# A change to a kernel

A Trainium2 kernel in Tile. Each change is traced through the code before it is run; then its result is given, and at the end why.

## The inputs

The reference program's inputs, by name, type and shape:

~~~text
x: float32 [4, 1024, 256]
ctx_1024: float32 [4, 77, 256]
L0_xattn_Wq: float32 [256, 1024]
L0_xattn_bq: float32 [1024]
L0_xattn_Wk: float32 [256, 1024]
L0_xattn_bk: float32 [1024]
L0_xattn_Wv: float32 [256, 1024]
L0_xattn_bv: float32 [1024]
L0_xattn_Wo: float32 [1024, 256]
L0_xattn_bo: float32 [256]
L0_xattn_gamma: float32 [256]
L0_xattn_beta: float32 [256]
L0_ffn_Wg: float32 [256, 32]
L0_ffn_W1: float32 [32, 256, 128]
L0_ffn_W2: float32 [32, 128, 256]
L0_ffn_W3: float32 [32, 256, 128]
L0_ffn_Ws1: float32 [256, 256]
L0_ffn_Ws2: float32 [256, 256]
L0_ffn_Ws3: float32 [256, 256]
~~~

## The kernel

This version passes the check below. Parts that the changes do not touch are left out, as marked.

~~~python
from contextlib import ExitStack, contextmanager
import concourse.bass as bass
import concourse.tile as tile
from concourse import mybir
from concourse.bass import ds
from concourse.masks import make_identity, make_upper_triangular
from concourse._compat import with_exitstack
F32 = mybir.dt.float32
I32 = mybir.dt.int32
U32 = mybir.dt.uint32
AF = mybir.ActivationFunctionType
ALU = mybir.AluOpType
AX = mybir.AxisListType
P = 128
NE = 32
NOSYNC = mybir.DependencyInfo(mybir.DependencyClass.NoSync, mybir.DependencyReason.DATA)
SYNC = mybir.DependencyInfo(mybir.DependencyClass.Sync, mybir.DependencyReason.DATA)
TOPK = 4
LINES = 33
PLACES = LINES * P
AUX = 16
@with_exitstack
# ... lines 23 to 45 left out
):
    nc = tc.nc
    T, D = x.shape
    B, SK, _ = cx.shape
    HD = Wq.shape[1]
    NH, DH = 16, 64
    NM = HD // P
    KC = D // P
    TB = 512
    NB = T // TB
    NC = TB // P
    HS = Ws1.shape[1]
    H = W1.shape[2]
    CAP = 4 * T * TOPK // NE
    NJ = T * TOPK // P + NE
    NA, BA = 64, 6
    NM_ = T * TOPK // P
    RG = 8
    assert BA * TB * TOPK - NE * (P - 1) > (NA - 1) * P
    ROW = D + AUX
    IDX, CODE, WGT, OFF = D, D + TOPK, D + 2 * TOPK, D + 3 * TOPK
    NK = NC * TOPK
    KEYS = NH * SK
    KT = (KEYS + P - 1) // P
    GROUPS = ((0, 6), (6, 11), (11, 16))
    const = ctx.enter_context(tc.tile_pool(name="const", bufs=1))
    dram = ctx.enter_context(tc.tile_pool(name="dram", bufs=1, space=bass.MemoryType.DRAM))
    ps = ctx.enter_context(tc.tile_pool(name="ps", bufs=8, space=bass.MemoryType.PSUM))
    xr = dram.tile([NE * PLACES + P, ROW], F32, tag="xr", name="xr")
    ys = dram.tile([T * TOPK + NJ * P, D], F32, tag="ys", name="ys")
    def bank(name):
        return ps.tile([P, 512], F32, tag="bank", name=name)
    ident = const.tile([P, P], F32, name="ident")
    make_identity(nc, ident)
    tri = const.tile([P, P], F32, name="tri")
    make_upper_triangular(nc, tri, diag=False)
    ones = const.tile([P, P], F32, name="ones")
    nc.gpsimd.memset(ones, 1.0)
    tri_in = const.tile([NE, NE], F32, name="tri_in")
    make_upper_triangular(nc, tri_in, diag=True)
    neg_half = const.tile([P, NC], F32, name="neg_half")
    nc.gpsimd.memset(neg_half, -0.5)
    iota_e = const.tile([P, NE], F32, name="iota_e")
    nc.gpsimd.iota(iota_e, [[1, NE]], base=0, channel_multiplier=0, allow_small_or_imprecise_dtypes=True)
    iota_j = const.tile([P, NJ], F32, name="iota_j")
    nc.gpsimd.iota(iota_j, [[1, NJ]], base=0, channel_multiplier=0, allow_small_or_imprecise_dtypes=True)
    iota_c = const.tile([P, T * TOPK // P], F32, name="iota_c")
# ... lines 93 to 99 left out
    iota_p = const.tile([P, 1], F32, name="iota_p")
    nc.gpsimd.iota(iota_p, [[0, 1]], base=0, channel_multiplier=1, allow_small_or_imprecise_dtypes=True)
    first_e = const.tile([NE, 1], F32, name="first_e")
# ... lines 103 to 109 left out
    y0 = [const.tile([P, NC, D], F32, name=f"y0_{b}") for b in range(NB)]
# ... lines 111 to 114 left out
    behind = const.tile([P, NJ], F32, name="behind")
# ... lines 116 to 122 left out
    xnd = dram.tile([NB, P, KC, TB], F32, tag="xnd", name="xnd")
    scatters, early, sents = [], [], []
    late_stack, att_stack, bw_stack = ExitStack(), ExitStack(), ExitStack()
    shx = ctx.enter_context(tc.tile_pool(name="shx", bufs=1))
    rt = ctx.enter_context(tc.tile_pool(name="rt", bufs=3, side="right"))
    sm = ctx.enter_context(tc.tile_pool(name="sm", bufs=4, side="right"))
    late = late_stack.enter_context(tc.tile_pool(name="late", bufs=1, side="right"))
    bw = bw_stack.enter_context(tc.tile_pool(name="bw", bufs=1, reuse_waits="tile"))
    gamma_b = late.tile([P, D], F32, name="gamma_b")
    beta_b = late.tile([P, D], F32, name="beta_b")
    wg = late.tile([P, KC, NE], F32, name="wg")
    EW = KC * 2 * H + D
    SEQ = KC * KEYS + KT * D
    we = bw.tile([P, NE * EW], F32, name="we")
# ... lines 137 to 140 left out
    def load_experts(e0, e1, part):
        if part < 4:
            k, i = part // 2, part % 2
            src = (W1, W3)[i][e0:e1, k * P : (k + 1) * P, :].rearrange("e p h -> p e h")
            nc.sync.dma_start(experts[:, e0:e1, (2 * k + i) * H : (2 * k + i + 1) * H], src)
        else:
            nc.sync.dma_start(experts[:, e0:e1, KC * 2 * H :], W2[e0:e1].rearrange("e h d -> h e d"))
    parts, e0 = {}, 0
    for b in range(B):
# ... lines 150 to 155 left out
    def load(blk):
        nc.sync.dma_start(y0[blk], x[blk * TB : (blk + 1) * TB, :].rearrange("(c p) d -> p c d", p=P))
        return y0[blk]
    def halves(b, k):
        f = KC * HD // 2 // k
        return [y0[b + i].rearrange("p c d -> p (c d)").rearrange("p (k f) -> p k f", f=f) for i in range(2)]
    with tc.tile_pool(name="prep", bufs=1) as prep:
        c_sb = prep.tile([P, NM, D], F32, tag="cw", name="c_sb")[:SK, :B, :]
        nc.sync.dma_start(c_sb, cx.rearrange("b s d -> s b d"))
        wv = halves(1, 1)
        for k in range(KC):
            nc.scalar.dma_start(wv[k][:, 0, :], Wv[k * P : (k + 1) * P, :])
        bv_s = prep.tile([P, NM], F32, name="bv_s")
        nc.sync.dma_start(bv_s, bv.rearrange("o (m p) -> p (o m)", p=P))
        bk_s = prep.tile([P, NM], F32, name="bk_s")
        nc.scalar.dma_start(bk_s, bk)
        bq_s = prep.tile([P, NM], F32, name="bq_s")
        nc.scalar.dma_start(bq_s, bq)
        bo_s = prep.tile([P, KC], F32, name="bo_s")
        nc.sync.dma_start(bo_s, bo.rearrange("(k p) -> p k", p=P))
        wo = halves(3, NM // 2)
        for i in range(2):
            nc.sync.dma_start(wo[i], Wo[i * HD // 2 : (i + 1) * HD // 2, :].rearrange("(m p) f -> p m f", p=P))
        wk = halves(5, 1)
        for k in range(KC):
            nc.scalar.dma_start(wk[k][:, 0, :], Wk[k * P : (k + 1) * P, :])
        xt_0 = load(0)
        wq = prep.tile([P, KC, HD], F32, name="wq")
        nc.sync.dma_start(wq, Wq.rearrange("(k p) f -> p k f", p=P))
        nc.scalar.dma_start(beta_b, beta.partition_broadcast(P))
        nc.scalar.dma_start(gamma_b, gamma.partition_broadcast(P))
        nc.scalar.dma_start(wg, Wg.rearrange("(k p) e -> p k e", p=P))
        cT = prep.tile([P, KC, B * SK], F32, name="cT")
# ... lines 189 to 195 left out
        def headed(w, bias, name):
            dst = prep.tile([P, NM, B * SK], F32, tag="kv", name=name)
# ... lines 198 to 214 left out
        vT = headed(wv, bv_s, "vT")
        def products(left, right, name):
            for m in range(NM):
                for k in range(KC):
                    for j in range(2):
# ... lines 220 to 222 left out
                        nc.tensor.matmul(
                            pm[:, : B * SK],
                            left[m // 4][r, m % 4, k * P : (k + 1) * P],
                            right[r, m, :],
                            start=True,
# ... lines 228 to 252 left out
        wqT = prep.tile([P, NM, D], F32, tag="cw", name="wqT")
# ... lines 254 to 275 left out
    wkp = att_stack.enter_context(tc.tile_pool(name="wkp", bufs=2))
    lt2 = late_stack.enter_context(tc.tile_pool(name="late2", bufs=1, side="right"))
    runs = {}
    @contextmanager
    def as_written():
        block = nc.cur_bb.bb
        if block is not runs.get(None):
            runs.clear()
            runs[None] = block
        n0 = len(block.instructions)
        yield
        assert nc.cur_bb.bb is block
        kinds = {i.name: "row" for i in scatters} | {i.name: "result" for i in sents}
        for i in block.instructions[n0:]:
            kind = kinds.get(i.name)
            before, run, of = runs.get(i.engine, ([], [], None))
            if kind is None or kind != of:
                before, run = run, []
            for name in before:
                tc.add_manual_dep(i, name, NOSYNC, reason="as written")
            runs[i.engine] = before, run + [i.name], kind
    def rstd_of(mv, eps, name):
        ve = sm.tile([P, NC], F32, tag="ve", name=f"ve_{name}")
        nc.gpsimd.tensor_scalar_add(ve, mv[:, :, 1], eps)
        rs = sm.tile([P, NC], F32, tag="rs", name=f"rs_{name}")
        nc.gpsimd.tensor_tensor(rs, ve, neg_half, ALU.pow)
        return rs
    def stats(mv, c, src, name):
        st = sm.tile([P, nc.vector.BN_STATS_DIM], F32, tag="st", name=f"st_{name}")
        nc.vector.bn_stats(st, src)
        nc.vector.bn_aggr(mv[:, c, :], st)
    def shift(mv, rs, name):
        sh = sm.tile([P, NC], F32, tag="sh", name=f"sh_{name}")
        nc.vector.scalar_tensor_tensor(sh, mv[:, :, 0], -1.0, rs, ALU.mult, ALU.mult)
        return sh
    def normal(dst, src, rs, sh, c):
        nc.scalar.activation(dst, src, AF.Identity, bias=sh[:, c : c + 1], scale=rs[:, c : c + 1])
    def means(name):
        return sm.tile([P, NC, 2], F32, tag="mv", name=f"mv_{name}", bufs=6)
    xts, qbs, qTs, mvs, probs, sums, pTs, xns, xnTs, lgs, ohs, tops, rows, hTs, pfs = ({} for _ in range(15))
    xts[0] = xt_0
    cums = {0: late.tile([P, NC, NE], F32, tag="cum", name="cum_0", bufs=2)}
    nc.gpsimd.memset(cums[0][:, 0, :], 0.0)
    NT = NB * NC
    sxs, sgs = {}, {}
    ws13 = shx.tile([P, KC, 2, HS], F32, name="ws13")
    ws2 = shx.tile([P, HS // P, D], F32, name="ws2")
    def measure_in(blk):
        mvs[blk, 1] = means(f"1_{blk}")
        for c in range(NC):
            stats(mvs[blk, 1], c, xts[blk][:, c, :], f"1_{blk}_{c}")
    def scale_in(blk):
        mv = mvs.pop((blk, 1))
        mvs[blk, 1] = mv, rstd_of(mv, 1e-5, f"1_{blk}")
    def norm_in(blk):
        xt = xts[blk]
        mv, rs = mvs.pop((blk, 1))
        sh = shift(mv, rs, f"1_{blk}")
        qb = late.tile([P, NC, D], F32, tag="qb", name=f"qb_{blk}", bufs=3)
        for c in range(NC):
            normal(qb[:, c, :], xt[:, c, :], rs, sh, c)
        qbs[blk] = qb
        mvs[blk] = means(f"2_{blk}")
    def keep(blk, c0, c1):
        for c in range(c0, c1):
            nc.vector.tensor_tensor(y0[blk][:, c, :], xts[blk][:, c, :], beta_b, ALU.add)
    def turn_in(blk):
        qb = qbs[blk]
        qT = wkp.tile([P, KC, TB], F32, tag="qT", name=f"qT_{blk}")
        for k in range(KC):
            pt = bank(f"pqT_{blk}_{k}")
            for c in range(NC):
                nc.tensor.transpose(pt[:, c * P : (c + 1) * P], qb[:, c, k * P : (k + 1) * P], ident)
            nc.scalar.copy(qT[:, k, :], pt)
        qTs[blk] = qT
    def bias_in(blk):
        nc.gpsimd.memset(qTs[blk][0:1, 0, :], 1.0)
    def scores(t, g):
        b, blk, o = t * P // (T // B), t // NC, t % NC * P
        h0, h1 = GROUPS[g]
        if g == 0:
            p = wkp.tile([P, NH, SK], F32, tag="p", name=f"p_{t}")
            su = sm.tile([P, NH], F32, tag="su", name=f"su_{t}", bufs=2)
            mx = sm.tile([P, NH], F32, tag="mx", name=f"mx_{t}", bufs=2)
# ... lines 360 to 373 left out
    def soften(t, g, sv):
        h0, h1 = GROUPS[g]
        su, mx = sums[t]
        for h in range(h0, h1):
            nc.scalar.activation(
                probs[t][:, h, :],
                sv[:, h - h0, :],
                AF.Exp,
                bias=mx[:, h : h + 1],
                accum_out=su[:, h : h + 1],
            )
    def invert(t):
        su, _ = sums[t]
        nc.vector.reciprocal(su, su)
    def divide(t):
        p, (su, _) = probs[t], sums.pop(t)
        for h0, h1 in GROUPS:
            nc.gpsimd.tensor_tensor(
                p[:, h0:h1, :],
                p[:, h0:h1, :],
                su[:, h0:h1].unsqueeze(2).to_broadcast([P, h1 - h0, SK]),
                ALU.mult,
            )
    def turn_p(t, i):
        p = probs[t].rearrange("p h s -> p (h s)")
        if i == 0:
            pTs[t] = wkp.tile([P, KT, P], F32, tag="pT", name=f"pT_{t}")
# ... lines 401 to 417 left out
    def output(t):
        b = t * P // (T // B)
        pT = pTs.pop(t)
        po = bank(f"po_{t}")
        for i in range(KT):
            n = min(P, KEYS - i * P)
            nc.tensor.matmul(
                po[:, :D], pT[:n, i, :], vo[b][:n, i, :], start=(i == 0), stop=(i == KT - 1)
            )
        return po
    def residual(t, po):
        blk, c = t // NC, t % NC
        qb = qbs[blk]
        nc.vector.tensor_tensor(qb[:, c, :], po[:, :D], qb[:, c, :], ALU.add)
        stats(mvs[blk], c, qb[:, c, :], f"2_{t}")
    def measure_out(blk, c0, c1):
        mv = mvs[blk]
        ve = sm.tile([P, NC], F32, tag="ve", name=f"ve_2_{blk}_{c0}")
        nc.gpsimd.tensor_scalar_add(ve[:, c0:c1], mv[:, c0:c1, 1], 1e-3)
        if c0 == 0:
            mvs[blk, 2] = sm.tile([P, NC], F32, tag="rs2", name=f"rs_2_{blk}", bufs=2)
        nc.gpsimd.tensor_tensor(mvs[blk, 2][:, c0:c1], ve[:, c0:c1], neg_half[:, c0:c1], ALU.pow)
    def settle(blk, c):
        y, qb = y0[blk], qbs[blk]
        mv, rs = mvs[blk], mvs[blk, 2]
        if c == 0:
            mvs[blk, 3] = means(f"3_{blk}")
        nc.vector.scalar_tensor_tensor(
            qb[:, c, :], qb[:, c, :], mv[:, c, 0:1], gamma_b, ALU.subtract, ALU.mult
        )
        nc.vector.scalar_tensor_tensor(
            y[:, c, :], qb[:, c, :], rs[:, c : c + 1], y[:, c, :], ALU.mult, ALU.add
        )
        stats(mvs[blk, 3], c, y[:, c, :], f"3_{blk}_{c}")
        if c == NC - 1:
            qbs.pop(blk), mvs.pop(blk), mvs.pop((blk, 2))
    def measure_ffn(blk):
        mv = mvs.pop((blk, 3))
        mvs[blk, 3] = mv, rstd_of(mv, 1e-5, f"3_{blk}")
    def norm_ffn(blk):
        y = y0[blk]
        mv3, rs3 = mvs.pop((blk, 3))
        sh = shift(mv3, rs3, f"3_{blk}")
        xn = rt.tile([P, NC, ROW], F32, tag="xn", name=f"xn_{blk}")
        for c in range(NC):
            normal(xn[:, c, :D], y[:, c, :], rs3, sh, c)
        xns[blk] = xn
    def turn_ffn(blk):
        xn = xns[blk]
        xnT = lt2.tile([P, KC, TB], F32, tag="xnT", name=f"xnT_{blk}", bufs=2)
# ... lines 468 to 472 left out
        if blk < NB - 2:
            nc.sync.dma_start(xnd[blk], xnT)
        else:
            sxs[blk] = xnT
        xnTs[blk] = xnT
    def gate(blk):
# ... lines 479 to 491 left out
    def turn_gate(blk):
        pr = sm.tile([P, NC, NE], F32, tag="pr", name=f"pr_{blk}", bufs=2)
        flat = pr.rearrange("p c e -> p (c e)")
        nc.scalar.copy(flat, lgs.pop(blk)[:, :P])
        lt = bank(f"lt_{blk}")
        nc.tensor.transpose(lt[:, :P], flat, ident)
        lgs[blk] = lt, pr
    def chances(blk):
        lt, pr = lgs.pop(blk)
        lv = lt[:, : NC * NE].rearrange("p (c e) -> p c e", e=NE)
        mx = sm.tile([P, NC], F32, tag="rmx", name=f"rmx_{blk}", bufs=2)
        nc.vector.tensor_reduce(mx, lv, AX.X, ALU.max)
        nc.vector.tensor_tensor(pr, lv, mx.unsqueeze(2).to_broadcast([P, NC, NE]), ALU.subtract)
        lgs[blk] = pr
    def powers(blk):
        nc.scalar.activation(lgs[blk], lgs[blk], AF.Exp)
    def choose(blk):
        pr = lgs.pop(blk)
        su = sm.tile([P, NC], F32, tag="rsu", name=f"rsu_{blk}", bufs=2)
        top = sm.tile([P, NC, 8], F32, tag="top", name=f"top_{blk}", bufs=2)
        ti = sm.tile([P, NC, 8], U32, tag="ti", name=f"ti_{blk}", bufs=2)
        for c in range(NC):
            nc.vector.max(top[:, c, :], pr[:, c, :])
            nc.vector.max_index(ti[:, c, :], top[:, c, :], pr[:, c, :])
        nc.vector.tensor_reduce(su, pr, AX.X, ALU.add)
        nc.vector.reciprocal(su, su)
        wt = sm.tile([P, NC, TOPK], F32, tag="wt", name=f"wt_{blk}", bufs=2)
        nc.vector.tensor_tensor(
            wt, top[:, :, :TOPK], su.unsqueeze(2).to_broadcast([P, NC, TOPK]), ALU.mult
        )
        idx = sm.tile([P, NK], F32, tag="idx", name=f"idx_{blk}", bufs=2)
        nc.vector.tensor_copy(idx.rearrange("p (c k) -> p c k", k=TOPK), ti[:, :, :TOPK])
        tops[blk] = wt, idx
    def mark(blk):
        _, idx = tops[blk]
        oh = lt2.tile([P, NK, NE], F32, tag="oh", name=f"oh_{blk}")
        nc.vector.tensor_tensor(
            oh,
            iota_e.unsqueeze(1).to_broadcast([P, NK, NE]),
            idx.unsqueeze(2).to_broadcast([P, NK, NE]),
            ALU.is_equal,
        )
        mask = sm.tile([P, NC, NE], F32, tag="mask", name=f"mask_{blk}", bufs=2)
        nc.vector.tensor_reduce(mask, oh.rearrange("p (c k) e -> p c e k", k=TOPK), AX.X, ALU.add)
        cums[blk + 1] = late.tile([P, NC, NE], F32, tag="cum", name=f"cum_{blk + 1}", bufs=2)
        for c in range(NC):
            to = cums[blk][:, c + 1, :] if c < NC - 1 else cums[blk + 1][:, 0, :]
            nc.vector.tensor_tensor(to, cums[blk][:, c, :], mask[:, c, :], ALU.add)
        ohs[blk] = oh, mask
    def count(blk):
        _, mask = ohs[blk]
        pf = bank(f"pf_{blk}")
        for w, m in ((tri, mask), (ones, cums.pop(blk))):
            nc.tensor.matmul(
                pf[:, : NC * NE], w, m.rearrange("p c e -> p (c e)"), start=(w is tri), stop=(w is ones)
            )
        pfs[blk] = pf
    def place(blk):
        oh, _ = ohs.pop(blk)
        (wt, idx), xn = tops.pop(blk), xns[blk]
        pos = sm.tile([P, NK], F32, tag="pos", name=f"pos_{blk}", bufs=2)
        pf = pfs.pop(blk)
        fours = [a.rearrange("p (c k) -> p c k", k=TOPK) for a in (idx, iota_c[:, blk * NK : (blk + 1) * NK], pos)]
        nc.gpsimd.tensor_copy(xn[:, :, IDX : IDX + TOPK], fours[0])
        nc.gpsimd.tensor_copy(xn[:, :, CODE : CODE + TOPK], fours[1])
        nc.gpsimd.memset(xn[:, :, OFF:], 0.0)
        oh4 = oh.rearrange("p (c k) e -> p c k e", k=TOPK)
        nc.vector.tensor_tensor(
            oh4,
            oh4,
            pf[:, : NC * NE].rearrange("p (c e) -> p c e", e=NE).unsqueeze(2).to_broadcast([P, NC, TOPK, NE]),
            ALU.mult,
        )
        nc.vector.tensor_reduce(pos, oh, AX.X, ALU.add)
        row = sm.tile([P, NK], I32, tag="row", name=f"row_{blk}", bufs=2)
        nc.vector.scalar_tensor_tensor(row, idx, float(PLACES), pos, ALU.mult, ALU.add)
        nc.vector.scalar_tensor_tensor(
            xn[:, :, WGT : WGT + TOPK], fours[2], float(CAP), wt, ALU.is_lt, ALU.mult
        )
        rows[blk] = row
    def send(blk, i0, i1):
        row, xn = rows[blk], xns[blk]
        for i in range(i0, i1):
            c = i // TOPK
            sct = nc.gpsimd.indirect_dma_start(
                out=xr,
                out_offset=bass.IndirectOffsetOnAxis(ap=row[:, i : i + 1], axis=0),
                in_=xn[:, c, :],
                in_offset=None,
            )
            tc.declare_no_dep(sct.ins, group="rows", reason="distinct rows")
            tc.add_to_no_dep_group("rows", sct.ins)
            scatters.append(sct.ins)
            if blk < BA:
                early.append(sct.ins)
            else:
                tc.declare_no_dep(sct.ins, group="firsts", reason="distinct rows")
                tc.add_to_no_dep_group("lates", sct.ins)
    def fetch_shared(blk, engine):
        sxs[blk] = sxp.tile([P, KC, TB], F32, tag="sx", name=f"sx_{blk}")
        engine.dma_start(sxs[blk], xnd[blk])
    def shared_in(blk, f, act):
        if f == 0:
            hTs[blk] = hs.tile([P, HS // P, TB], F32, tag="hT", name=f"hT_{blk}")
        xnT = sxs[blk]
        ph = [bank(f"ph{i}_{blk}_{f}") for i in range(2)]
        for i in range(2):
            for k in range(KC):
                nc.tensor.matmul(
                    ph[i],
                    ws13[:, k, i, f * P : (f + 1) * P],
                    xnT[:, k, :],
                    start=(k == 0),
                    stop=(k == KC - 1),
                )
        sg = hs.tile([P, TB], F32, tag="sg", name=f"sg_{blk}_{f}", bufs=2)
        nc.scalar.activation(sg, ph[0], act, scale=0.5 if act == AF.Tanh else 1.0)
        sgs[blk, f] = sg, ph, act
    def shared_mid(blk, f):
        sg, ph, act = sgs.pop((blk, f))
        if act == AF.Silu:
            nc.vector.tensor_tensor(hTs[blk][:, f, :], ph[1], sg, ALU.mult)
        else:
            nc.vector.scalar_tensor_tensor(sg, sg, 1.0, ph[0], ALU.add, ALU.mult)
            nc.vector.scalar_tensor_tensor(hTs[blk][:, f, :], sg, 0.5, ph[1], ALU.mult, ALU.mult)
    def shared_out(blk):
        hT = hTs[blk]
        for c2 in range(NC // 2):
            pz = bank(f"pz_{blk}_{c2}")
            for c in range(2):
                for f in range(HS // P):
                    nc.tensor.matmul(
                        pz[:, c * D : (c + 1) * D],
                        hT[:, f, (2 * c2 + c) * P : (2 * c2 + c + 1) * P],
                        ws2[:, f, :],
                        start=(f == 0),
                        stop=(f == HS // P - 1),
                    )
            sgs[blk, 2 + c2] = pz
    def shared_add(blk, then=None):
        for c2 in range(NC // 2):
            pz = sgs.pop((blk, 2 + c2))
            yv = y0[blk][:, 2 * c2 : 2 * c2 + 2, :].rearrange("p c d -> p (c d)")
            nc.vector.tensor_tensor(yv, pz, yv, ALU.add)
            if then:
                then(2 * blk + c2)
    measure_in(0)
    scale_in(0)
    norm_in(0)
    turn_in(0)
    bias_in(0)
    keep(0, 0, NC)
    xts[1] = load(1)
    with as_written():
        for t in range(NT):
            blk, c = t // NC, t % NC
            ffn, old = blk - 1, blk - 2
            ahead = blk + 1 < NB
            if c == 0 and blk + 2 < NB:
                xts[blk + 2] = load(blk + 2)
            if t == 0:
                nc.sync.dma_start(xr[NE * PLACES :, :], none)
                nc.sync.dma_start(
                    xr[: NE * PLACES, :].rearrange("(e q) r -> q e r", q=PLACES)[:P],
                    none.unsqueeze(1).to_broadcast([P, NE, ROW]),
                )
            if t == 18:
                nc.sync.dma_start(ws13[:, :, 0, :], Ws1.rearrange("(k p) f -> p k f", p=P))
                nc.sync.dma_start(ws13[:, :, 1, :], Ws3.rearrange("(k p) f -> p k f", p=P))
                nc.sync.dma_start(ws2, Ws2.rearrange("(k p) f -> p k f", p=P))
            if t in parts:
                load_experts(*parts[t])
            if c == 1 and ahead:
                scale_in(blk + 1)
            if c == 1 and ffn >= 0:
                measure_out(ffn, 2, 4)
            if c == 3 and ahead:
                bias_in(blk + 1)
            if c == 3:
                measure_out(blk, 0, 2)
            if c == 3 and ffn >= 0:
                measure_ffn(ffn)
            if c == 1 and old >= 0:
                gate(old)
            if c == 3 and old >= 0:
                count(old)
            sv = [scores(t, g) for g in range(2)]
            if c == 1 and old >= 0:
                turn_gate(old)
                chances(old)
            soften(t, 0, sv[0])
            if c == 1 and old >= 0:
                powers(old)
            soften(t, 1, sv[1])
            sv.append(scores(t, 2))
            if t >= 1:
                for i in range(3):
                    turn_p(t - 1, i)
            soften(t, 2, sv[2])
            if c == 0 and old >= 0:
                turn_ffn(old)
            if c == 2 and ahead:
                turn_in(blk + 1)
            if c == 0 and ahead:
                measure_in(blk + 1)
            if c == 1 and old >= 0:
                choose(old)
            if c == 2 and old >= 0:
                mark(old)
            if c == 3 and old >= 0:
                place(old)
            invert(t)
            divide(t)
            if c == 1 and ahead:
                norm_in(blk + 1)
            if c == 3 and ffn >= 0:
                norm_ffn(ffn)
            if c == 3:
                settle(blk, 0)
            elif ffn >= 0:
                settle(ffn, c + 1)
            if c >= 2 and ahead:
                keep(blk + 1, 2 * c - 4, 2 * c - 2)
            if t >= 11:
                b11, c11 = divmod(t - 11, NC)
                send(b11, c11 * TOPK, (c11 + 1) * TOPK)
            if t >= 1:
                residual(t - 1, output(t - 1))
        z, y = NB - 1, NB - 2
        assert BA == y
        msum_a = sm.tile([P, NE], F32, tag="msum_a", name="msum_a", bufs=1)
        nc.vector.tensor_copy(msum_a, cums[BA][:, 0, :])
        left = [(y - 1, i) for i in range(NK)]
        def sends(n):
            for blk, i in left[:n]:
                send(blk, i, i + 1)
            del left[:n]
        del left[:4]
        measure_out(z, 2, 3)
        settle(z, 1)
        sends(3)
        turn_ffn(y)
        for i in range(3):
            turn_p(NT - 1, i)
        settle(z, 2)
        residual(NT - 1, output(NT - 1))
        measure_out(z, 3, 4)
        gate(y)
        turn_gate(y)
        chances(y)
        powers(y)
        settle(z, 3)
        sends(2)
        measure_ffn(z)
    att_stack.close()
    hs_stack = ExitStack()
    hs = hs_stack.enter_context(tc.tile_pool(name="hs", bufs=1))
    tb = hs_stack.enter_context(tc.tile_pool(name="tb", bufs=1))
    tabs = {}
    e_col = tb.tile([NE, P], F32, name="e_col")
    k_a = tb.tile([NE, 1], F32, name="k_a")
    def tables(which, pairs, n):
        def small(name, dt=F32):
            return tb.tile([NE, 1], dt, tag=f"{name}_{which}", name=f"{name}_{which}")
        def wide(name, p=NE, dt=F32):
            return tb.tile([p, n], dt, tag=f"{name}_{which}" if p != NE else name, name=f"{name}_{which}")
        first = which == "a"
        p_cnt = bank(f"p_cnt_{which}")
        nc.tensor.matmul(p_cnt[:NE, 0:1], pairs, ones[:, 0:1], start=True, stop=True)
        cnt = small("cnt")
        nc.vector.tensor_copy(cnt, p_cnt[:NE, 0:1])
        n_up = small("n_up", I32)
        nc.vector.tensor_scalar_add(n_up, cnt, 0.0 if first else float(P - 1))
        n_sh = small("n_sh", I32)
        nc.vector.tensor_single_scalar(n_sh, n_up, 7, op=ALU.logical_shift_right)
        nt = small("nt")
        nc.vector.tensor_copy(nt, n_sh)
        if first:
            nc.vector.tensor_scalar(e_col, ones[:NE, :], iota_p[:NE, :], None, ALU.mult)
        else:
            nc.vector.tensor_tensor(nt, nt, k_a, ALU.subtract)
            most = small("most")
            nc.vector.tensor_scalar(most, cnt, -float(P), 0.0, ALU.add, ALU.max)
        yield
        p_end = bank(f"p_end_{which}")
        nc.tensor.matmul(p_end[:NE, 0:1], tri_in, nt, start=True, stop=True)
        end, start = small("end"), small("start")
        nc.vector.tensor_copy(end, p_end[:NE, 0:1])
        nc.vector.tensor_tensor(start, end, nt, ALU.subtract)
        if first:
            nc.vector.tensor_scalar(start, start, float(NA), None, ALU.min)
            nc.vector.tensor_scalar(end, end, float(NA), None, ALU.min)
            nc.vector.tensor_tensor(k_a, end, start, ALU.subtract)
            base = start
        else:
            base = small("base")
            nc.vector.tensor_tensor(base, start, k_a, ALU.subtract)
        yield
        oj, t1, t2 = wide("oj"), wide("t1"), wide("t2")
        nc.vector.tensor_scalar(oj, iota_j[:NE, :n], start, None, ALU.is_ge)
        nc.vector.tensor_scalar(t1, iota_j[:NE, :n], end, None, ALU.is_ge)
        nc.vector.tensor_tensor(oj, oj, t1, ALU.subtract)
        nc.vector.tensor_scalar(t2, iota_j[:NE, :n], base, float(P), ALU.subtract, ALU.mult)
        if not first:
            nc.vector.tensor_copy(t1, t2)
            nc.vector.tensor_scalar(t2, t2, most, None, ALU.min)
            nc.vector.tensor_tensor(t1, t1, t2, ALU.subtract)
            nc.vector.tensor_tensor(t1, t1, oj, ALU.mult)
        nc.vector.scalar_tensor_tensor(t2, t2, first_e, oj, ALU.add, ALU.mult)
        yield
        p_r = bank(f"p_r_{which}")
        nc.tensor.matmul(p_r[0:1, :n], ones[:NE, 0:1], t2, start=True, stop=True)
        p_e = bank(f"p_e_{which}")
        nc.tensor.matmul(p_e[:, :n], e_col, oj, start=True, stop=True)
        r_tab, e_tab = wide("r_tab", 1, I32), wide("e_tab", 1, I32)
        nc.vector.tensor_scalar_add(r_tab, p_r[0:1, :n], float(NE * PLACES))
        e_all, again = wide("e_all", P), None
        nc.vector.tensor_copy(e_all, p_e[:, :n])
        nc.vector.tensor_copy(e_tab, e_all[0:1, :])
        if not first:
            p_lo = bank(f"p_lo_{which}")
            nc.tensor.matmul(p_lo[:, :n], ones[:NE, :], t1, start=True, stop=True)
            again = wide("again", P)
            nc.vector.tensor_scalar(again, p_lo[:, :n], iota_p, None, ALU.is_gt)
        tabs[which] = r_tab, e_tab, e_all, again
        if not first:
            p_n = bank("p_n")
            nc.tensor.matmul(p_n[0:1, 0:1], nt, ones[:NE, 0:1], start=True, stop=True)
            n_i = tb.tile([1, 1], I32, name="n_i")
            nc.vector.tensor_scalar(n_i, p_n[0:1, 0:1], float(RG - 1 + NA - NM_), 0.0, ALU.add, ALU.max)
            n_more = tb.tile([1, 1], I32, name="n_more")
            nc.vector.tensor_single_scalar(n_more, n_i, 3, op=ALU.logical_shift_right)
            tabs["more"] = n_more
        yield
    with as_written():
        for part in range(5):
            load_experts(*parts[NT + 1 + part])
        ta = tables("a", msum_a, NA)
        choose(y)
        shared_in(y, 0, AF.Tanh)
        norm_ffn(z)
        mark(y)
        sends(7)
        shared_mid(y, 0)
        next(ta)
        shared_in(y, 1, AF.Tanh)
        turn_ffn(z)
        count(y)
        gate(z)
        next(ta)
        place(y)
        assert not left
        left += [(y, i) for i in range(NK)]
        turn_gate(z)
        chances(z)
        powers(z)
        next(ta)
        shared_mid(y, 1)
        shared_out(y)
        next(ta)
        choose(z)
        shared_in(z, 0, AF.Silu)
        mark(z)
        count(z)
        msum_z = sm.tile([P, NE], F32, tag="msum_z", name="msum_z", bufs=1)
        nc.vector.tensor_copy(msum_z, cums[NB][:, 0, :])
        tz = tables("z", msum_z, NJ - NA)
        sends(5)
        shared_mid(z, 0)
        place(z)
        left += [(z, i) for i in range(NK)]
        shared_in(z, 1, AF.Silu)
        shared_add(y)
        shared_mid(z, 1)
        sends(11)
        shared_out(z)
        shared_add(z)
    late_stack.close()
    sxp = ctx.enter_context(tc.tile_pool(name="sxp", bufs=3, side="right"))
    def registers(table, j0, engine, most):
        _, vals = nc.values_load_multi_w_load_instructions(
            table[0:1, j0 : j0 + RG],
            engines=[engine],
            min_val=0,
            max_val=most,
            skip_runtime_bounds_check_because="whole numbers by their making",
        )
        return vals
    bp_stack = ExitStack()
    bp = bp_stack.enter_context(tc.tile_pool(name="bp", bufs=2, reuse_waits="tile"))
    ev, groups = [], {}
    def table(j):
        return (*tabs["a"], j) if j < NA else (*tabs["z"], j - NA)
    def fetch(j):
        g = bp.tile([P, RG, ROW], F32, tag="g", name=f"g_{j}")
        r_tab, e_tab, _, _, jt = table(j)
        for i, r in enumerate(registers(r_tab, jt, mybir.EngineType.SP, NE * PLACES)):
            got = nc.sync.dma_start(g[:, i, :], xr[ds(r, P), :])
            for x in early if j < NA else scatters:
                tc.add_manual_dep(got.ins, x.name, SYNC, reason="reads what was scattered")
            if j < NA:
                tc.declare_no_dep(got.ins, group="lates", reason="distinct rows")
                tc.add_to_no_dep_group("firsts", got.ins)
        ev.extend(registers(e_tab, jt, mybir.EngineType.PE, NE - 1))
        groups[j // RG] = [g]
    def find(j, step):
        n = groups[j // RG]
        g = n[0]
        _, _, e_all, again, jt = table(j)
        if step == 0:
            eq = bp.tile([P, RG, TOPK], F32, tag="eq", name=f"eq_{j}")
            nc.vector.tensor_tensor(
                eq,
                g[:, :, IDX : IDX + TOPK],
                e_all[:, jt : jt + RG].unsqueeze(2).to_broadcast([P, RG, TOPK]),
                ALU.is_equal,
            )
            n += [eq, None]
            if again is not None:
                none_ = bp.tile([P, RG], F32, tag="none_", name=f"none_{j}")
                nc.vector.tensor_tensor(none_, g[:, :, OFF], again[:, jt : jt + RG], ALU.max)
                n[2] = none_
        elif step == 1:
            cw = bp.tile([P, RG, 2, TOPK], F32, tag="cw", name=f"cw_{j}")
            nc.vector.tensor_tensor(
                cw,
                g[:, :, CODE : CODE + 2 * TOPK].rearrange("p g (i k) -> p g i k", k=TOPK),
                n[1].unsqueeze(2).to_broadcast([P, RG, 2, TOPK]),
                ALU.mult,
            )
            own = bp.tile([P, RG, 2], F32, tag="own", name=f"own_{j}")
            nc.vector.tensor_reduce(own, cw, AX.X, ALU.add)
            n.append(own)
        else:
            place_ = bp.tile([P, RG], I32, tag="place", name=f"place_{j}")
            if n[2] is None:
                nc.vector.tensor_copy(place_, n[3][:, :, 0])
            else:
                far = bp.tile([P, RG], F32, tag="far", name=f"far_{j}")
                nc.vector.tensor_tensor(far, behind[:, j : j + RG], n[3][:, :, 0], ALU.subtract)
                nc.vector.tensor_tensor(far, far, n[2], ALU.mult)
                nc.vector.tensor_tensor(place_, n[3][:, :, 0], far, ALU.add)
            n.append(place_)
    def expert_in(j, _):
        g = groups[j // RG][0]
        pt = bank(f"pgT_{j}")
        for k in range(KC):
            nc.tensor.transpose(pt[:, k * P : (k + 1) * P], g[:, j % RG, k * P : (k + 1) * P], ident)
        gT = bp.tile([P, KC, P], F32, tag="gT", name=f"gT_{j}")
        nc.vector.tensor_copy(gT.rearrange("p k t -> p (k t)"), pt[:, :D])
        return gT
    def expert_mid(j, gT):
        ph = bank(f"peh_{j}")
        for k in range(KC):
            nc.tensor.matmul(
                ph[:, : 2 * H],
                gT[:, k, :],
                we[:, ds(ev[j] * EW + k * 2 * H, 2 * H)],
                start=(k == 0),
                stop=(k == KC - 1),
            )
        h = bp.tile([P, H], F32, tag="h", name=f"h_{j}")
        nc.scalar.activation(h, ph[:, :H], AF.Silu)
        nc.vector.tensor_tensor(h, ph[:, H : 2 * H], h, ALU.mult)
        return h
    def expert_turn(j, h):
        pt = bank(f"phT_{j}")
        nc.tensor.transpose(pt[:, :P], h, ident)
        hT = bp.tile([P, P], F32, tag="ehT", name=f"ehT_{j}")
        nc.scalar.copy(hT, pt[:, :P])
        return hT
    def expert_out(j, hT):
        py = bank(f"py_{j}")
        nc.tensor.matmul(py[:, :D], hT, we[:, ds(ev[j] * EW + KC * 2 * H, D)], start=True, stop=True)
        y = bp.tile([P, D], F32, tag="y", name=f"y_{j}", bufs=6)
        own, place_ = groups[j // RG][3:]
        i = j % RG
        nc.vector.tensor_scalar(y, py[:, :D], own[:, i, 1:2], None, ALU.mult)
        sent = nc.gpsimd.indirect_dma_start(
            out=ys,
            out_offset=bass.IndirectOffsetOnAxis(ap=place_[:, i : i + 1], axis=0),
            in_=y,
            in_offset=None,
        )
        tc.declare_no_dep(sent.ins, group="results", reason="distinct places")
        tc.add_to_no_dep_group("results", sent.ins)
        sents.append(sent.ins)
    steps = [expert_in, expert_mid, expert_turn, expert_out]
    made = {}
    with as_written():
        fetch(0)
        for j in range(NM_ + len(steps)):
            if j % RG == 1 and j + RG - 1 <= NM_:
                fetch(j + RG - 1)
            if j in (4 * RG + 4, 5 * RG + 4, 6 * RG + 4):
                fetch_shared(j // RG - 4, nc.sync)
            for i, step in enumerate(steps):
                jj = j - i
                if 0 <= jj < NM_:
                    made[jj, i + 1] = step(jj, made.pop((jj, i), None))
            if j % 3 == 0:
                sends(1)
            if j in (2, 5, 8, 11):
                next(tz)
            if j < NM_ and j % RG in (0, 1, 2):
                find(j // RG * RG, j % RG)
            if j == NM_ - 2 * RG:
                more = {
                    e: nc.values_load(
                        tabs["more"],
                        engines=[e],
                        min_val=0,
                        max_val=(NJ - NM_) // RG,
                        skip_runtime_bounds_check_because="at most as many tiles as are laid out",
                    )
                    for e in mybir.ALL_ENGINES
                }
                tc.switch_hint(more, (NJ - NM_) // RG + 1, label="more")
            if j == NM_:
                shared_in(0, 0, AF.Silu)
            if j == NM_ + 1:
                shared_mid(0, 0)
                shared_in(0, 1, AF.Silu)
            if j == NM_ + 2:
                shared_mid(0, 1)
                fetch_shared(3, nc.scalar)
    ahead = groups[NM_ // RG][0]
    for n in tc.Switch(more, (NJ - NM_) // RG + 1, hint="more"):
        end = NM_ + n * RG
        groups.clear(), made.clear()
        groups[NM_ // RG] = [ahead]
        del ev[NM_ + RG :]
        with as_written():
            for j in range(NM_, end + len(steps)):
                if j % RG == 1 and j + RG - 1 < end:
                    fetch(j + RG - 1)
                for i, step in enumerate(steps):
                    jj = j - i
                    if NM_ <= jj < end:
                        made[jj, i + 1] = step(jj, made.pop((jj, i), None))
                if j < end and j % RG in (0, 1, 2):
                    find(j // RG * RG, j % RG)
                if j == end:
                    shared_out(0)
                if j == end + 1:
                    shared_add(0)
    bp_stack.close()
    hs_stack.close()
    bw_stack.close()
    hs = ctx.enter_context(tc.tile_pool(name="hs2", bufs=2))
    tl = ctx.enter_context(tc.tile_pool(name="tl", bufs=8))
    HC = NC // 2
    ysk = ys[: T * TOPK, :].rearrange("(b c p k) d -> b p c k d", c=HC, p=P, k=TOPK)
    def gather(hb):
        blk, c0 = hb // 2, hb % 2 * HC
        g = tl.tile([P, HC, TOPK, D], F32, tag="gy", name=f"gy_{hb}")
        got = nc.sync.dma_start(g, ysk[hb])
        for x in sents:
            tc.add_manual_dep(got.ins, x.name, SYNC, reason="reads what was scattered")
        return hb, g
    def gathered(hb, g):
        blk, c0 = hb // 2, hb % 2 * HC
        y = y0[blk][:, c0 : c0 + HC, :]
        nc.vector.tensor_tensor(g[:, :, :2, :], g[:, :, :2, :], g[:, :, 2:, :], ALU.add)
        nc.vector.tensor_tensor(y, y, g[:, :, 0, :], ALU.add)
        nc.vector.tensor_tensor(y, y, g[:, :, 1, :], ALU.add)
    def store(hb):
        blk, c0 = hb // 2, hb % 2 * HC
        r0 = hb * HC * P
        nc.scalar.dma_start(
            out[r0 : r0 + HC * P, :].rearrange("(c p) d -> p c d", p=P), y0[blk][:, c0 : c0 + HC, :]
        )
    NS = NB - 2
    order = [*range(2 * NS, 2 * NB), *range(2 * NS)]
    adding = [[], [0, 1, 2, 3], [4, 5, 6], [7, 8, 9], [10, 11, 12], [13, 14, 15]]
    with as_written():
        come = [gather(hb) for hb in order[:8]]
        def add(i):
            gathered(*come[i])
            if i + 8 < 2 * NB:
                come.append(gather(order[i + 8]))
        shared_in(1, 0, AF.Silu)
        shared_in(1, 1, AF.Silu)
        shared_mid(1, 0)
        for blk in range(1, NS):
            todo = list(adding[blk])
            last = blk == NS - 1
            if blk + 3 < NS:
                fetch_shared(blk + 3, nc.scalar)
            for i in todo[:1]:
                add(i)
            shared_mid(blk, 1)
            for i in adding[blk - 1]:
                store(order[i])
            if last:
                store(order[todo[0]])
            if not last:
                shared_in(blk + 1, 0, AF.Silu)
            shared_out(blk)
            for i in todo[1:2]:
                add(i)
            if not last:
                shared_mid(blk + 1, 0)
                shared_in(blk + 1, 1, AF.Silu)
            for i in todo[2:]:
                add(i)
            shared_add(blk, store if last else None)
_OUT = ((4, 1024, 256), "float32")
def kernel(**inputs):
    import numpy as _np
    import concourse.bacc as _bacc
    import concourse.tile as _tile
    from concourse import mybir as _mybir
    from concourse.bass_utils import run_bass_kernel_spmd as _run
    given = {k: _np.asarray(a) for k, a in inputs.items()}
    att, ffn = "L0_xattn_", "L0_ffn_"
    def columns(a):
        return a.reshape(-1, P).T
    laid = {
        "x": given["x"].reshape(-1, given["x"].shape[-1]),
        "ctx": given["ctx_1024"],
        "Wq": given[att + "Wq"],
        "bq": columns(given[att + "bq"]),
        "Wk": given[att + "Wk"],
        "bk": columns(given[att + "bk"]),
        "Wv": given[att + "Wv"],
        "bv": given[att + "bv"].reshape(1, -1),
        "Wo": given[att + "Wo"],
        "bo": given[att + "bo"],
        "gamma": given[att + "gamma"],
        "beta": given[att + "beta"],
        "Wg": given[ffn + "Wg"],
        "W1": given[ffn + "W1"],
        "W2": given[ffn + "W2"],
        "W3": given[ffn + "W3"],
        "Ws1": given[ffn + "Ws1"],
        "Ws2": given[ffn + "Ws2"],
        "Ws3": given[ffn + "Ws3"],
    }
    nc = _bacc.Bacc("TRN2", target_bir_lowering=False, num_devices=1)
    arrays, args = {}, []
    for name, a in laid.items():
        a = _np.ascontiguousarray(a)
        arrays[f"in_{name}"] = a
        args.append(nc.dram_tensor(f"in_{name}", a.shape, _mybir.dt.from_np(a.dtype), kind="ExternalInput").ap())
    shape, dtype = _OUT
    o = nc.dram_tensor(
        "out_0", (shape[0] * shape[1], shape[2]), _mybir.dt.from_np(_np.dtype(dtype)), kind="ExternalOutput"
    )
    args.append(o.ap())
    with _tile.TileContext(nc) as tc:
        kernel_body(tc, *args)
    r = _run(nc, [arrays], core_ids=[0])
    return r.results[0]["out_0"].reshape(shape)
~~~

## The check

Each version is built for the chip and then run in the instruction-level simulator with its race detector on. The run must end, and the outputs must be finite and agree with the reference within bounds. A version can fail by a data race, a semaphore race, a deadlock, NaN or inf, wrong values, a read of memory that it has not written, or a refusal by the build. The simulator fills memory that was never written with NaN and refuses most reads of bytes that still belong to an earlier tile. Tile gives a tile its slot at its first write; tiles of one tag take their slots in the order in which the code first writes them, while other ready work may be reordered; a deadlock over slots is found when the kernel is built.

## Change 1, to the kernel above

~~~diff
--- before.py
+++ after.py
@@ -717,6 +717,9 @@
                 send(b11, c11 * TOPK, (c11 + 1) * TOPK)
             if t >= 1:
                 residual(t - 1, output(t - 1))
+        sxs[0] = late.tile([P, NC, D], F32, tag="qb", name="sx_0", bufs=3)
+        sxs[0] = sxs[0].rearrange("p c d -> p (c d)").rearrange("p (k t) -> p k t", k=KC)
+        nc.sync.dma_start(sxs[0], xnd[0])
         z, y = NB - 1, NB - 2
         assert BA == y
         msum_a = sm.tile([P, NE], F32, tag="msum_a", name="msum_a", bufs=1)
@@ -847,23 +850,30 @@
         powers(z)
         next(ta)
         shared_mid(y, 1)
+        shared_in(0, 0, AF.Silu)
+        choose(z)
         shared_out(y)
         next(ta)
-        choose(z)
-        shared_in(z, 0, AF.Silu)
         mark(z)
+        shared_mid(0, 0)
+        shared_in(0, 1, AF.Silu)
         count(z)
         msum_z = sm.tile([P, NE], F32, tag="msum_z", name="msum_z", bufs=1)
         nc.vector.tensor_copy(msum_z, cums[NB][:, 0, :])
         tz = tables("z", msum_z, NJ - NA)
-        sends(5)
-        shared_mid(z, 0)
+        sends(12)
         place(z)
         left += [(z, i) for i in range(NK)]
+        shared_mid(0, 1)
+        shared_in(z, 0, AF.Silu)
+        shared_add(y)
+        shared_out(0)
+        shared_mid(z, 0)
         shared_in(z, 1, AF.Silu)
-        shared_add(y)
+        shared_add(0)
         shared_mid(z, 1)
-        sends(11)
+        sends(20)
+        assert not left
         shared_out(z)
         shared_add(z)
     late_stack.close()
@@ -984,13 +994,11 @@
             if j % RG == 1 and j + RG - 1 <= NM_:
                 fetch(j + RG - 1)
             if j in (4 * RG + 4, 5 * RG + 4, 6 * RG + 4):
-                fetch_shared(j // RG - 4, nc.sync)
+                fetch_shared(j // RG - 3, nc.sync)
             for i, step in enumerate(steps):
                 jj = j - i
                 if 0 <= jj < NM_:
                     made[jj, i + 1] = step(jj, made.pop((jj, i), None))
-            if j % 3 == 0:
-                sends(1)
             if j in (2, 5, 8, 11):
                 next(tz)
             if j < NM_ and j % RG in (0, 1, 2):
@@ -1008,13 +1016,13 @@
                 }
                 tc.switch_hint(more, (NJ - NM_) // RG + 1, label="more")
             if j == NM_:
-                shared_in(0, 0, AF.Silu)
+                shared_in(1, 0, AF.Silu)
             if j == NM_ + 1:
-                shared_mid(0, 0)
-                shared_in(0, 1, AF.Silu)
+                shared_mid(1, 0)
+                shared_in(1, 1, AF.Silu)
             if j == NM_ + 2:
-                shared_mid(0, 1)
-                fetch_shared(3, nc.scalar)
+                shared_mid(1, 1)
+                fetch_shared(4, nc.scalar)
     ahead = groups[NM_ // RG][0]
     for n in tc.Switch(more, (NJ - NM_) // RG + 1, hint="more"):
         end = NM_ + n * RG
@@ -1032,9 +1040,9 @@
                 if j < end and j % RG in (0, 1, 2):
                     find(j // RG * RG, j % RG)
                 if j == end:
-                    shared_out(0)
+                    shared_out(1)
                 if j == end + 1:
-                    shared_add(0)
+                    shared_add(1)
     bp_stack.close()
     hs_stack.close()
     bw_stack.close()
@@ -1063,17 +1071,17 @@
         )
     NS = NB - 2
     order = [*range(2 * NS, 2 * NB), *range(2 * NS)]
-    adding = [[], [0, 1, 2, 3], [4, 5, 6], [7, 8, 9], [10, 11, 12], [13, 14, 15]]
+    adding = [[], [], [0, 1, 2, 3], [4, 5, 6, 7], [8, 9, 10, 11], [12, 13, 14, 15]]
     with as_written():
         come = [gather(hb) for hb in order[:8]]
         def add(i):
             gathered(*come[i])
             if i + 8 < 2 * NB:
                 come.append(gather(order[i + 8]))
-        shared_in(1, 0, AF.Silu)
-        shared_in(1, 1, AF.Silu)
-        shared_mid(1, 0)
-        for blk in range(1, NS):
+        shared_in(2, 0, AF.Silu)
+        shared_in(2, 1, AF.Silu)
+        shared_mid(2, 0)
+        for blk in range(2, NS):
             todo = list(adding[blk])
             last = blk == NS - 1
             if blk + 3 < NS:
~~~

### Trace

1. The hunks, in order.
 a. After the `t` loop: a ninth tile of tag `qb` in `late`, viewed as [P, 2, 512], filled by `nc.sync.dma_start(sxs[0], xnd[0])`.
 b. Second `as_written`: block 0's shared FFN is put between those of y and z. Touches `hT`, `sg`, `bank` and `y0[0]`. `sends(5)` and `sends(11)` become `sends(12)` and `sends(20)`.
 c. Fetch loop: `fetch_shared` takes blocks 1, 2, 3, and `sends(1)` is removed.
 d. `j == NM_` onward: block 1 replaces block 0, and `fetch_shared(4, nc.scalar)` replaces block 3.
 e. Switch: `shared_out(1)` and `shared_add(1)`.
 f. Tail: `adding` is rewritten and the loop starts at block 2.

2. Constants. T = 4·1024 = 4096, so NB = 8, NC = 4, NS = 6, KC = 2, NK = 16 and NM_ = 128. y = 6 and z = 7. `HC` = 2, so a half block hb has 256 rows and hb runs 0..15.

3. Hunk a: does the new tile fit, and does its slot come free? One tile is 4·256 = 1024 floats per partition, and the view is 2·512 = 1024, so shape and bytes agree and `late` does not grow. `qb_0`..`qb_7` come first. The ninth tile can take the slot of `qb_5`, whose last access is `settle(5, 3)` at t = 26 (ffn = 5, c = 2). `qb_6` ends at t = 30 and `qb_7` is still live, which leaves room among three slots. `xnd[0]` is written by `nc.sync.dma_start(xnd[blk], xnT)` in `turn_ffn(0)`, at t = 8, since 0 < NB - 2. Both sides are tracked tiles, so the read waits for the write. Both `shared_in(0, ·)` come before `late_stack.close()`.

4. Hunk b, `hT` with bufs=1: does a new tile ask for the slot while the old one still has readers? The order is `shared_mid(y,1)`, `shared_out(y)` (last read of `hT_6`), `shared_mid(0,0)` (first write of `hT_0`), `shared_mid(0,1)`, `shared_out(0)`, then `shared_mid(z,0)`. The earlier `shared_in(0,0)` calls `hs.tile` but does not write it, and the slot is given at the first write. Every last read precedes the next first write in the code. `sg`, with two slots, is written and consumed in pairs without more than two live.

5. Hunk b, banks: from `shared_out(y)` the allocations are pz 2, p_r and p_e 2, ph of (0,1) 2, pf_7 1, ph of (z,0) 2. Suppose at worst that the ninth had to wait for y's first pz bank, freed by `shared_add(y)`. Is that a cycle? On VectorE `shared_add(y)` follows `shared_mid(0,1)` and precedes `shared_mid(z,0)`. It needs only earlier matmuls and `y0[6]`, so it can run while TensorE waits. There is no cycle.

6. Hunk b, values: `shared_in(0,0)` reads `ws13`, loaded at t = 18. `shared_add(0)` pops `sgs[0, 2]` and `sgs[0, 3]`, set by `shared_out(0)` just before, and adds into `y0[0]`, already settled and normalised. The add reads one PSUM input, which VectorE permits.

7. Sends. 16 entries of block 5 lose 4, then 3 + 2 + 7 go, giving 0 at the first `assert not left`. Block 6 adds 16, `sends(12)` leaves 4, block 7 adds 16 to give 20, and `sends(20)` leaves 0. The second assert holds. `place(z)` fills `xn_7` and `rows[7]` before its sends. Removing `sends(1)` takes no wait from the fetches: those with j < 64 wait on `early`, the others on all of `scatters`, now complete before the loop.

8. Hunk c and d: the fetches at j = 36, 44, 52 are 36//8 - 3 = 1, then 2, 3. At j = 130 `sx_4` takes `sx_1`'s slot, whose last reader `shared_in(1,1)` came at j = 129. In the tail blk = 2 fetches 5 after `shared_in(2,1)`, and blk = 3 asks nothing as 6 < 6 is false. Blocks 1..5 all arrive under their names.

9. Hunk e: each case runs `shared_out(1)` then `shared_add(1)`, on `hT_1` written by `shared_mid(1,0)` and `shared_mid(1,1)` before the Switch. The pops match the sets in every case.

10. Hunk f, additions. `order` is [12, 13, 14, 15, 0, 1, ..., 11], so `order[i]` is i + 12 for i < 4 and i - 4 otherwise. The lists for blk 2..5 are 0-3, 4-7, 8-11, 12-15. Each `add(i)` finds `come[i]`: 8 entries at first, and each add up to i = 7 appends one. All 16 are added once.

11. Hunk f, stores: is every half block stored? `for i in adding[blk - 1]: store(order[i])` gives:
 - blk 2: `adding[1]` is empty.
 - blk 3: i 0-3, hb 12-15.
 - blk 4: i 4-7, hb 0-3.
 - blk 5: i 8-11, hb 4-7.
 At blk 5 `last` holds: `store(order[todo[0]])` is i = 12, hb 8. Then `shared_add(blk, store)` calls `then(2 * blk + c2)`, hb 10 and 11. The total is 0-8, 10, 11, 12-15, which is 15 of 16. hb 9 (i = 13) is absent.

12. Does another line store hb 9? Before the change `adding[5]` was [13, 14, 15]: i = 13 went by `todo[0]`, and 14 and 15 went by `shared_add`. With four entries `todo[1]` = 13 is added by `todo[1:2]`, but no store names it. Block 5's loop body is the last of the kernel, and `store` is the only printed writer of `out`. Rows 9·256 = 2304 to 2559 of `out_0` get no write.

13. What do those rows hold? Memory never written is NaN in the simulator, and the output is a DRAM tensor of kind ExternalOutput which nothing else fills. If the output buffer were cleared instead, the rows would be finite and wrong.

14. Weighing. The slots, banks, sends and fetch renumbering of the earlier hunks close. The missing store of hb 9 is certain on every schedule, does not stop the build or the run, and should first show as NaN in 256 output rows. Wrong finite values are the lesser alternative. The left-out parts do not bear on it.

Verdict before the run: it produces NaN or inf (chance of passing: 3 in 100).

### Result

The version produced NaN or inf.

~~~text
output 0 (4, 1024, 256): relative error nan (under 2e-2 is asked for); farthest at (2, 256, 0): nan for -1.0813653469085693; 65536 of 1048576 elements are not finite
~~~

## Trying a fix

Steps 11 and 12 found it: half block 9 (i = 13) is never stored. The message's 65536 elements are 256 rows of 256, and (2, 256, 0) is row 2304 = 9·256. The repair must store it after `add(13)`, so beside that add.

~~~diff
--- before.py
+++ after.py
@@ -1099,4 +1099,6 @@
             for i in todo[1:2]:
                 add(i)
+                if last:
+                    store(order[i])
             if not last:
                 shared_mid(blk + 1, 0)
~~~

At block 5 the new line stores half block 9 after its gathered sums; `shared_add(4)` finished in the loop before, so `y0[4]` is complete. All 16 half blocks are then stored once. The store adds a wait on the ScalarE queue for VectorE, with no cycle, and takes no new tile. A value error elsewhere, hidden behind the nan relative error, is the remaining risk, and a small one. Chance of passing: 93 in 100.

The patched version passed the check.

The pass confirms that the missing store was the only fault the check met, and that the other hunks hold together as one version; no hunk was run alone, and the patched version was not run on a chip. The patch cures the fault. It gives up nothing of the change: the new store waits for sums that it must contain, and the printed code shows no other half block left out.

## Why change 1 failed

Every half block must go through `store` at least once after its last addition, because `store` is the only printed writer of `out`. The rule comes from the code.

Before the change, the last block's list held three entries, and three fitted exactly: `store(order[todo[0]])` served one, and `shared_add` with `store` served the two half blocks of the last block itself. A fourth entry has no store of its own.

On a chip the same rows would be left unwritten, so the output would be wrong there too (not run).

The trace in hindsight. The forecast of the trace was right. Step 11 decided it by listing the stored half blocks, and step 12 by finding no later line that stores the absent one; both hold. The result settles the doubt in step 13: the rows held NaN, not cleared memory. The patched version leaves the `qb` slot reuse, the bank order, the sends and the fetch numbering of steps 3 to 9 unchanged, and it passes in the simulator. Step 3 rests partly on `turn_ffn`, whose middle lines are left out.

To carry over. When a change regroups the work lists of a loop, expand every slice and every special case for the last trip, and list which output pieces each store names until every piece has a store after its last addition.
